# A change to a kernel

A Trainium2 kernel in raw Bass for eight cores. Each change is traced through the code before it is run; then its result is given, and at the end why.

## The inputs

The reference program's inputs, by name, type and shape, before any split over the cores:

~~~text
L0_attn_u: float32 [8, 512, 128]
L0_attn_W_in: float32 [772, 128]
L0_attn_conv_w: float32 [512, 1, 4]
L0_attn_conv_b: float32 [512]
L0_attn_W_rxbc: float32 [512, 256]
L0_attn_W_rdt: float32 [4, 256]
L0_attn_dt_bias: float32 [4]
L0_attn_A_log: float32 [4]
L0_attn_D_param: float32 [4]
L0_attn_norm_w: float32 [256]
L0_attn_W_out: float32 [128, 256]
L0_ffn_centroids: float32 [8, 128]
L0_ffn_ln_g: float32 [8, 128]
L0_ffn_ln_b: float32 [8, 128]
L0_ffn_w1: float32 [8, 512, 128]
L0_ffn_b1: float32 [8, 512]
L0_ffn_w2: float32 [8, 128, 512]
L0_ffn_b2: float32 [8, 128]
L1_attn_Wq: float32 [128, 128]
L1_attn_Wk: float32 [128, 128]
L1_attn_Wv: float32 [128, 128]
L1_ffn_cn_w1: float32 [128, 128]
L1_ffn_cn_b1: float32 [128]
L1_ffn_cn_w2: float32 [128, 64]
L1_ffn_cn_b2: float32 [64]
L1_ffn_cn_w3: float32 [64, 32]
L1_ffn_cn_b3: float32 [32]
L1_ffn_cn_w4: float32 [32, 1]
L1_ffn_cn_b4: float32 [1]
L1_ffn_gc_w1: float32 [128, 64]
L1_ffn_gc_b1: float32 [64]
L1_ffn_gc_w2: float32 [64, 32]
L1_ffn_gc_b2: float32 [32]
L1_ffn_gc_w3: float32 [32, 1]
L1_ffn_gc_b3: float32 [1]
L1_ffn_adaptive_range: float32 [1]
L2_attn_W_kqv: float32 [384, 128]
L2_ffn_gate_w: float32 [16, 128]
L2_ffn_w_gate: float32 [16, 128, 64]
L2_ffn_w_up: float32 [16, 128, 64]
L2_ffn_w_down: float32 [16, 64, 128]
L2_ffn_sw_gate: float32 [128, 64]
L2_ffn_sw_up: float32 [128, 64]
L2_ffn_sw_down: float32 [64, 128]
L3_attn_q_w: float32 [128, 128]
L3_attn_q_b: float32 [128]
L3_attn_k_w: float32 [128, 128]
L3_attn_k_b: float32 [128]
L3_attn_v_w: float32 [128, 128]
L3_attn_v_b: float32 [128]
L3_attn_out_w: float32 [128, 128]
L3_attn_out_b: float32 [128]
L3_attn_rel_embed: float32 [40, 16]
L3_attn_gru_const: float32 [1, 16, 1, 1]
L3_attn_gru_w: float32 [8, 8]
L3_attn_gru_b: float32 [8]
L3_ffn_W_exp: float32 [128, 512]
L3_ffn_b_exp: float32 [512]
L3_ffn_up_weights: float32 [9, 256, 2, 2]
L3_ffn_up_bias: float32 [512]
L3_ffn_down_weights: float32 [9, 256, 2, 2]
L3_ffn_W_con: float32 [512, 128]
L3_ffn_b_con: float32 [128]
L3_ffn_down_bias: float32 [128]
~~~

## The kernel

This version passes the check below. Parts that the changes do not touch are left out, as marked.

~~~python
from contextlib import ExitStack, contextmanager
import numpy as np
import concourse.bass as bass
from concourse import mybir
F32 = mybir.dt.float32
ACT = mybir.ActivationFunctionType
ALU = mybir.AluOpType
AX = mybir.AxisListType
P = 128
CORES = 8
NT = 512
TOK = NT
CK = TOK // P
CH = P
NCHK = TOK // CH
CHUNKS = [slice(k * CH, (k + 1) * CH) for k in range(NCHK)]
LN_EPS = 1e-5
@contextmanager
def stage(nc, *names):
    with signals(nc, *names) as own:
        with nc.Block() as block:
            yield block, own
@contextmanager
def signals(nc, *names):
    with ExitStack() as ctx:
        own = {n: ctx.enter_context(nc.semaphore(n)) for n in names}
        yield own
        numbers = sorted(s.num for s in own.values())
        first = 0
        for i in range(len(numbers)):
            if i + 1 == len(numbers) or numbers[i + 1] != numbers[i] + 1:
                nc.gpsimd.sem_clear(range(numbers[first], numbers[i] + 1))
                first = i + 1
        nc.all_engine_barrier()
def layernorm_stage(nc, mem, src, dst, meanwhile=None, issue=None, loaded=None):
    xc, sq, rs, ps = mem["ln_xc"], mem["ln_sq"], mem["ln_rs"], mem["ps"]
    ones = mem["ones_mean"]
    with stage(nc, "mean_ready", "centred", "squared", "var_ready", "ln_done", "rstd_ready") as (block, s):
        if meanwhile is not None:
            @block.gpsimd
            def _(pool):
                meanwhile(pool)
        if issue is not None:
            @block.sync
            def _(sp):
                issue(sp)
        @block.tensor
        def _(pe):
            if loaded is not None:
                loaded(pe)
            for k in range(NCHK):
                pe.matmul(ps[k][:, 0:CH], ones[:, :], src[:, CHUNKS[k]], start=True, stop=True).then_inc(s["mean_ready"], 1)
            for k in range(NCHK):
                pe.wait_ge(s["squared"], k + 1)
                pe.matmul(ps[NCHK + k][:, 0:CH], ones[:, :], sq[:, k, :], start=True, stop=True).then_inc(s["var_ready"], 1)
        @block.scalar
        def _(act):
            for k in range(NCHK):
                act.wait_ge(s["centred"], k + 1)
                act.activation(sq[:, k, :], xc[:, k, :], ACT.Square).then_inc(s["squared"], 1)
            for k in range(NCHK):
                act.wait_ge(s["var_ready"], k + 1)
                act.activation(rs[:, k, :], ps[NCHK + k][:, 0:CH], ACT.Ln, bias=mem["eps"][:, 0:1]).then_inc(s["ln_done"], 1)
                act.wait_ge(s["ln_done"], k + 1)
                act.activation(rs[:, k, :], rs[:, k, :], ACT.Exp, scale=-0.5).then_inc(s["rstd_ready"], 1)
        @block.vector
        def _(dve):
            for k in range(NCHK):
                dve.wait_ge(s["mean_ready"], k + 1)
                dve.tensor_tensor(xc[:, k, :], src[:, CHUNKS[k]], ps[k][:, 0:CH], ALU.subtract).then_inc(s["centred"], 1)
            for k in range(NCHK):
                dve.wait_ge(s["centred"], k + 1)
                dve.wait_ge(s["rstd_ready"], k + 1)
                dve.tensor_tensor(dst[:, CHUNKS[k]], xc[:, k, :], rs[:, k, :], ALU.mult)
NE = 8
FT = 4
NHM = 4
HF = 64
DI = NHM * HF
C_T, B_T, X_T = 0, 1, (2, 3)
PRE = (B_T, C_T, X_T[0], X_T[1])
HN = CK * NHM
BT_COLS = (CK - 1) * P
START_SWEEPS = 2
# ... lines 85 to 91 stand in the diff
def layer0(nc, mem, A, x1, f, pb, bias_dram, prepared, later):
    with ExitStack() as ctx:
        def sb(name, shape, dt=F32):
            return ctx.enter_context(nc.sbuf_tensor("l0_" + name, shape, dt))
        x0, xn = sb("x0", [P, TOK]), sb("xn", [P, TOK])
        gff = sb("gff", [P, TOK])
        w_out = sb("w_out", [P, 2, P])
        m = dict(
            w_r=sb("w_r", [P, W_PARTS, 2, 4 * P], BF16), w_rdt=sb("w_rdt", [P, 2, W_PARTS, NHM], BF16), Yb=sb("Yb", [P, 2, 1 + TOK], BF16), dtb=sb("dtb", [P, CK * NHM]), a_neg=sb("a_neg", [P, CK * NHM]),
            d_diag=sb("d_diag", [P, 2, P]), upto=sb("upto", [P, P]), after=sb("after", [P, P]),
            zs=sb("zs", [P, 2, TOK]), pin=sb("pin", [P, 4, TOK]), dt_raw=sb("dt_raw", [P, CK * NHM]), Y=sb("Y", [P, 2, TOK]),
            act=sb("act", [P, 4, TOK]), bT=sb("bT", [P, CK - 1, P]), Gm=sb("Gm", [P, CK, P]), decay=sb("decay", [P, CK, NHM, P]),
            GM=sb("GM", [P, CK, NHM, P]), lda_upto=sb("lda_upto", [P, CK, NHM, P]), dtx=sb("dtx", [P, CK, DI]), dtxe=sb("dtxe", [P, CK - 1, DI]),
            S=sb("S", [P, CK - 1, DI]), E=sb("E", [P, 2, TOK]), t1=sb("t1", [P, 2, TOK]), g=sb("g", [P, 2, TOK]), rs=sb("rs", [P, TOK]),
            small=sb("small", [P, 2 * CK * NHM]), **{k: sb(k, [P, CK * NHM]) for k in ("dtr", "dt_w", "dt_abs", "dt", "lda", "dt_end")})
        m["ident"], m["ones"] = mem["ident"], mem["ones"]
        start = dict(m, low=True, **{k: sb("start_" + k, list(m[k].shape), BF16) for k in START_WEIGHTS}, **{k: halved(m[k]) for k in START_BUFFERS})
        flag, worst = sb("flag", [1, 1], mybir.dt.int32), sb("worst", [P, 1])
        mix = mixture_memory(sb, pb[:, :, :].rearrange("p h c -> p (h c)"), mem, A, xn, gff)
        mix["coef_dram"] = nc.dram_tensor("moe_coef", (NE, TOK), F32, kind="Internal").ap()
        with signals(nc, *ROUTED) as routed:
            with ExitStack() as setup, signals(nc, "x_loaded", "prepare_loaded", "mixer_loaded") as own:
                def own_sb(name, shape, dt=F32):
                    return setup.enter_context(nc.sbuf_tensor("l0_" + name, shape, dt))
                w_in = m["dtx"][:, :, :].rearrange("p a b -> p (a b)")[:, 0:6 * P].rearrange("p (k e) -> p k e", k=6)
                w_dt = own_sb("w_dt", [P, NHM])
                raw = [m[n][:, :, :, :].rearrange("p c h t -> p (c h t)")[:, k * (3 + TOK):(k + 1) * (3 + TOK)] for n, k in
                       (("decay", 0), ("decay", 1), ("decay", 2), ("lda_upto", 0))]
                conv_w, conv_b, vec = own_sb("conv_w", [P, 4, 4]), own_sb("conv_b", [P, 4]), own_sb("vec", [P, 4])
                w_raw = mix["cbc"][:, 0:2, :]
                wdt_raw = own_sb("wdt_raw", [P, 2, NHM])
                loads = [(w_in[:, :, :], A["w_in"]), (w_dt[:, :], A["w_dt"]), (w_raw, A["w_r"]), (wdt_raw[:, :, :], A["w_rdt"]),
                         (w_out[:, :, :], A["w_out"]), (conv_w[:, :, :], A["conv_w"]), (conv_b[:, :], A["conv_b"]), (vec[:, :], A["vec"]),
                         (m["dtb"][:, :], A["dt_bias"]), (m["a_neg"][:, :], A["A_log"]), (m["upto"][:, :], A["upto"]), (m["after"][:, :], A["after"])]
                prepare = prepare_memory(lambda name, shape: setup.enter_context(nc.sbuf_tensor("l3_" + name, shape, F32)), m, A)
                def first_loads(sp):
                    sp.dma_start(x0[:, :], A["x0"]).then_inc(own["x_loaded"], 16)
                    for dst, src in prepare["loads"]:
                        sp.dma_start(dst, src).then_inc(own["prepare_loaded"], 16)
                layernorm_stage(nc, mem, x0, xn, None, first_loads, lambda pe: pe.wait_ge(own["x_loaded"], 16))
                prepare_stage(nc, mem, own["prepare_loaded"], f, prepare, bias_dram, prepared,
                              [(dst, src, prepared["moe_loaded"]) for dst, src in mix["loads"][:MIX_FIRST]]
                              + [(dst, src, own["mixer_loaded"]) for dst, src in loads]
                              + [(dst, src, prepared["experts_loaded"]) for dst, src in mix["loads"][MIX_FIRST:]])
                mixer_setup(nc, mem, own, 16 * len(loads), m, start, mix, prepared["moe_loaded"], routed, w_in, w_dt, raw, conv_w, conv_b, vec, w_out,
                            w_raw, wdt_raw, later)
            out = dict(worst=worst, flag=flag, w_out=w_out, x0=x0, x1=x1, gate=gff, scaled=mix["tmp"][0])
# ... lines 139 to 149 stand in the diff
                @block.vector
                def _(dve):
                    dve.tensor_copy(worst[:, :], worst[:, :])
        nc.end_all_ifs()
def halved(t):
    dims = [f"d{n}" for n in range(len(t.shape) - 1)]
    flat = t[tuple(slice(None) for _ in t.shape)].rearrange(f"p {' '.join(dims)} -> p ({' '.join(dims)})")
    half = flat[:, 0:int(np.prod(t.shape[1:])) // 2].bitcast(mybir.dt.bfloat16)
    return half.rearrange(f"p ({' '.join(dims)}) -> p {' '.join(dims)}", **dict(zip(dims[:-1], t.shape[1:-1])))
def starting_weights(pool, m, start):
    for k in START_WEIGHTS[1:]:
        whole = tuple(slice(None) for _ in m[k].shape)
        pool.tensor_copy(start[k][whole], m[k][whole])
ROUTED = ("pick_done", "pick_stored", "pick_spread", "ct_done", "stored", "spread", "t_ready")
def mixer_setup(nc, mem, own, all_loaded, m, start, w, first_loaded, routed, w_in, w_dt, raw, conv_w, conv_b, vec, w_out, w_raw, wdt_raw, later):
    ps = mem["ps"]
    pin, zs, xn = m["pin"], m["zs"], w["xn"]
    aff, affx, ea, key, rank, coef = (w[n] for n in ("aff", "affx", "ea", "key", "rank", "coef"))
    first = 16 * MIX_FIRST
    with stage(nc, "raw_zero", "expd", "scaled", "diag", "projected", "dt_mm", "moved", "newest", "conv", "ln_mm", "ln_c", "ln_sq", "ln_ln", "ln_rs", "xh_done",
               "aff_mm", "a1", "ea_done", "a2", "mx", "eq", "k2", "oh", "coef_done", "pick_mm", "ct_mm", "wdt") as (block, s):
        @block.sync
        def _(sp):
            pick_dram = nc.dram_tensor("moe_pick", (NE, TOK), F32, kind="Internal").ap()
            sp.wait_ge(routed["pick_done"], 1)
            sp.dma_start(pick_dram, w["pickT"][:, :]).then_inc(routed["pick_stored"], 16)
            sp.wait_ge(routed["ct_done"], 1)
            sp.dma_start(w["coef_dram"], w["coefT"][:, :]).then_inc(routed["stored"], 16)
            sp.wait_ge(routed["pick_stored"], 16)
            sp.dma_start(w["xe"][:, :, :], pick_dram.partition_broadcast(P)).then_inc(routed["pick_spread"], 16)
            for dst, src, done in later:
                sp.dma_start(dst, src).then_inc(done, 16)
        @block.gpsimd
        def _(pool):
            for r in raw:
                pool.memset(r[:, 0:3], 0.0).then_inc(s["raw_zero"], 1)
            pool.memset(m["Yb"][:, :, 0:1], 0.0)
            pool.memset(m["E"][:, :, 0:P], 0.0)
            pool.wait_ge(s["ln_c"], 1)
            pool.wait_ge(s["ln_rs"], 1)
            pool.tensor_tensor(w["xh"], w["xh"], w["rstd"], ALU.mult).then_inc(s["xh_done"], 1)
            pool.wait_ge(own["mixer_loaded"], all_loaded)
            pool.tensor_tensor(wdt_raw[:, :, :], wdt_raw[:, :, :], vec[:, 2:4][:, :, None].to_broadcast([P, 2, NHM]), ALU.mult).then_inc(s["wdt"], 1)
            for part in range(W_PARTS):
                pool.wait_ge(s["wdt"], 2 * part + 1)
                pool.tensor_copy(m["w_rdt"][:, :, part, :], wdt_raw[:, :, :]).then_inc(s["wdt"], 1)
                if part < W_PARTS - 1:
                    pool.wait_ge(s["wdt"], 2 * part + 2)
                    pool.tensor_tensor(wdt_raw[:, :, :], wdt_raw[:, :, :], m["w_rdt"][:, :, part, :], ALU.subtract).then_inc(s["wdt"], 1)
            pool.wait_ge(s["diag"], 2)
            starting_weights(pool, m, start)
        @block.tensor
        def _(pe):
            pe.wait_ge(first_loaded, first)
            pe.matmul(ps[6][:, :], mem["ones_mean"][:, :], xn[:, :], start=True, stop=True).then_inc(s["ln_mm"], 1)
            for t in range(CK):
                last = pe.matmul(ps[7][:, t * NE:(t + 1) * NE], xn[:, t * P:(t + 1) * P], w["cent"][:, :], start=True, stop=True)
            last.then_inc(s["aff_mm"], 1)
            pe.wait_ge(own["mixer_loaded"], all_loaded)
            for k in range(4):
                pe.matmul(ps[k][:, :], w_in[:, k, :], xn[:, :], start=True, stop=True).then_inc(s["projected"], 1)
            pe.wait_ge(s["ln_sq"], 1)
            pe.matmul(ps[6][:, :], mem["ones_mean"][:, :], w["sq"], start=True, stop=True).then_inc(s["ln_mm"], 1)
            pe.wait_ge(s["oh"], 1)
            for t in range(CK):
                last = pe.transpose(ps[7][0:NE, t * P:(t + 1) * P], key[:, t, :], mem["ident"][:, :])
            last.then_inc(s["pick_mm"], 1)
            for k in range(4, 6):
                pe.matmul(ps[k][:, :], w_in[:, k, :], xn[:, :], start=True, stop=True).then_inc(s["projected"], 1)
            pe.wait_ge(s["coef_done"], 1)
            pe.wait_ge(s["newest"], 1)
            for t in range(CK):
                last = pe.transpose(ps[0][0:NE, t * P:(t + 1) * P], coef[:, t, :], mem["ident"][:, :])
            last.then_inc(s["ct_mm"], 1)
            pe.wait_ge(s["newest"], 2)
            for c in range(CK):
                last = pe.matmul(ps[1][:, c * NHM:(c + 1) * NHM], xn[:, c * P:(c + 1) * P], w_dt[:, :], start=True, stop=True)
            last.then_inc(s["dt_mm"], 1)
        @block.scalar
        def _(act):
# ... lines 230 to 264 left out
        def _(dve):
# ... lines 266 to 294 left out
            for pair in ((0, 1), (2, 3)):
                for tap in range(3):
                    for k in pair:
# ... lines 298 to 303 left out
                        dve.scalar_tensor_tensor(pin[:, k, :], raw[k][:, tap:tap + TOK], conv_w[:, k, tap:tap + 1], pin[:, k, :],
# ... lines 305 to 310 left out
def mixture_memory(sb, lent, mem, A, xn, gff):
    w = dict(xn=xn, gff=gff)
    at = 0
    for name, shape in (("w1", (NE, FT * P)), ("w2", (NE, FT, P)), ("cbc", (NE, TOK)), ("h", (FT, TOK))):
# ... lines 315 to 318 left out
    w.update(
        xe=sb("xe", [P, NE, TOK]), xh=mem["ln_xc"][:, :, :].rearrange("p k t -> p (k t)"),
# ... lines 321 to 323 left out
        coef=sb("coef", [P, CK, NE]), coefT=sb("coefT", [NE, TOK]), pickT=sb("pickT", [NE, TOK]))
# ... lines 325 to 348 left out
def recurrence(nc, mem, sweeps, out, w=None, loaded=None, routed=None):
# ... lines 350 to 370 left out
    with stage(nc, *PER_SWEEP, *(MIXED if w else ()), *(ENDING if out else ())) as (block, s):
# ... lines 372 to 380 left out
        def _(pe):
# ... lines 382 to 404 left out
            def sweep(k, m):
# ... lines 406 to 413 left out
                def feed_back(h):
                    if k:
                        need(pe, "fed_back", k - 1, h + 1)
                    for n, p in enumerate(PRE):
                        for part in range(parts):
                            last = pe.matmul(ps[n][:, :], w_r[:, part, h, p * P:(p + 1) * P], Yb[:, h, 0:TOK],
# ... lines 420 to 638 left out
        def _(dve):
# ... lines 640 to 757 left out
            if True:
# ... lines 759 to 770 left out
                dve.tensor_reduce(rs[0:1, 0:1], ps[1][0:1, 0:P], AX.X, ALU.max).then_inc(s["worst_done"], 1)
                dve.wait_ge(s["worst_done"], 2)
                dve.tensor_scalar(rs[0:1, 0:1], rs[0:1, 0:1], SETTLED, None, ALU.is_le).then_inc(s["worst_done"], 1)
# ... lines 774 to 823 left out
def layer1(nc, mem, x, W, stacks, all_loaded, bias_loads):
    with ExitStack() as ctx:
        def sb(name, shape, dt=F32):
            return ctx.enter_context(nc.sbuf_tensor("l1_" + name, shape, dt))
        xn = sb("xn", [P, TOK])
# ... lines 829 to 1301 left out
def layer2(nc, mem, x, W, stacks):
    ps = mem["ps"]
    NE, TOPK, NPAIR = 16, 8, 8
    with ExitStack() as ctx:
        def sb(name, shape, dt=F32):
            return ctx.enter_context(nc.sbuf_tensor("l2_" + name, shape, dt))
        xn, sat = sb("xn", [P, TOK]), sb("sat", [P, TOK])
# ... lines 1309 to 1311 left out
        NTILE = TOK // P
        sq = sb("sq", [P, TOK])
# ... lines 1314 to 1319 left out
        cT = sb("cT", [NE, TOK])
        share = sb("share", [P, NPAIR, TOK])
        with ExitStack() as attn, signals(nc, "sent", "c_stored", "c_spread", *STACKS_LOADED) as signal:
# ... lines 1323 to 1397 left out
            share_dram = nc.dram_tensor("l2_share_dram", (NPAIR, 2, TOK), F32, kind="Internal").ap()
# ... lines 1399 to 1406 left out
        sl, us = sb("sl", [P, 3, TOK]), sb("us", [P, 2, TOK])
# ... lines 1408 to 1579 left out
def layer3(nc, mem, x, W, stacks, f, pb, prepared):
    ps = mem["ps"]
    with ExitStack() as ctx:
        def sb(name, shape, dt=F32):
            return ctx.enter_context(nc.sbuf_tensor("l3_" + name, shape, dt))
        xn, sat = sb("xn", [P, TOK]), sb("sat", [P, TOK])
# ... lines 1586 to 1648 left out
        with ExitStack() as ffn:
# ... lines 1650 to 1652 left out
            FCH = TOK // NF
# ... lines 1654 to 1752 left out
def program(nc, A, out, layers=4):
    with ExitStack() as ctx:
        x1 = ctx.enter_context(nc.sbuf_tensor("x1", [P, TOK], F32))
# ... lines 1756 to 1788 left out
def kernel(**inputs):
# ... lines 1790 to 1794 left out
    out = nc.dram_tensor("out_x", (P, TOK), F32, kind="ExternalOutput").ap()
# ... lines 1796 to 1798 left out
~~~

## The check

Each version is built for the chip and then run in the instruction-level simulator with its race detector on. The run must end, and the outputs must be finite and agree with the reference within bounds. A version can fail by a data race, a semaphore race, a deadlock, NaN or inf, wrong values, a read of memory that it has not written, or a refusal by the build. The simulator fills memory that was never written with NaN and refuses most reads of bytes that still belong to an earlier tile.

## Change 1, to the kernel above

~~~diff
--- before.py
+++ after.py
@@ -85,7 +85,7 @@
 SWEEPS = 5
 MORE_SWEEPS = 3
 W_PARTS = 3
-SETTLED = 2.0 ** -13
+SETTLED = 2.0 ** -40
 START_BUFFERS = ("act", "bT", "GM", "lda_upto", "dtx", "dtxe", "S", "t1")
 START_WEIGHTS = ("lda", "d_diag", "upto", "after", "ident", "ones")
 BF16 = mybir.dt.bfloat16
@@ -139,11 +139,13 @@
             recurrence(nc, mem, [start] * START_SWEEPS + [m] * SWEEPS, out, mix, prepared["experts_loaded"], routed)
         settled = nc.values_load(flag[0:1, 0:1], min_val=0, max_val=1)
         with nc.If(settled < 1):
+            nc.all_engine_barrier()
             with nc.Fori(0, MORE_SWEEPS):
                 recurrence(nc, mem, [m], out)
             settled = nc.values_load(flag[0:1, 0:1], min_val=0, max_val=1)
             with nc.If(settled < 1):
-                with nc.Fori(0, TOK - SWEEPS - MORE_SWEEPS):
+                nc.all_engine_barrier()
+                with nc.Fori(0, 20):
                     recurrence(nc, mem, [m], out)
             nc.end_all_ifs()
             with stage(nc, "checked") as (block, s):
~~~

### Trace

1. The hunks.
   - Hunk 1: `SETTLED` goes from 2^-13 to 2^-40. It is the immediate in `dve.tensor_scalar(rs[0:1, 0:1], rs[0:1, 0:1], SETTLED, None, ALU.is_le)`, which feeds `flag`.
   - Hunk 2a: `nc.all_engine_barrier()` becomes the first statement of the outer `nc.If(settled < 1)`.
   - Hunk 2b: the same barrier becomes the first statement of the inner If, and its loop bound goes from `TOK - SWEEPS - MORE_SWEEPS` = 512 - 5 - 3 = 504 to 20. No buffer, bank, shape or semaphore name changes.

2. The constant. 2^-40 is about 9.1e-13, a normal fp32 number, and the compare stays on one element with the same operands and dtypes. With 2^-13 a small residue counted as settled; with 2^-40 only an almost exact fixed point does. So the outer branch is probably taken, and code that could be skipped before now executes. The remaining steps concern that branch.

3. Is `flag` safe? `settled = nc.values_load(flag[0:1, 0:1], ...)` lets each engine read `flag`, and the branch body rewrites it through `recurrence(nc, mem, [m], out)`. Engines run independently, so a late reader could meet the new write. The first added line makes all engines arrive after their load and before any recurrence block, which closes that pair. For the second load: the last loop trip leaves `stage`, and `signals` ends in `nc.all_engine_barrier()`, so the write precedes the read. The inner barrier then protects this read from the 20-trip loop. No load follows that loop inside layer 0.

4. Can the barriers hang? A barrier inside a branch needs all engines in that branch. They all load the same word, which stays unchanged until all have loaded it, so they decide alike. `signals` already places this same call inside both If bodies, so it is not a new kind of instruction there.

5. Semaphores over the trips. Each call opens `stage(nc, *PER_SWEEP, *ENDING)`, with `w` None and therefore no `MIXED`. First trip: counts start at 0. At its end gpsimd runs `sem_clear` over the stage's own numbers, then the barrier. Trip 2 of 3 starts at 0 again, as do trips 10 and 20 of the second loop. Absolute waits such as `dve.wait_ge(s["worst_done"], 2)` are therefore met by their own trip's increments. Fewer trips change no count within a trip.

6. Does the single-sweep call wait for an earlier sweep that does not exist? `feed_back` has `if k: need(pe, "fed_back", k - 1, h + 1)`; with one entry in `sweeps`, k is 0 and the wait is skipped. Its input `Yb[:, h, 0:TOK]` was left by the previous call, ordered by that call's closing barrier. Column 0 was zeroed in `mixer_setup`, so the read is not of unwritten memory.

7. Does state survive? The low-precision views from `halved` alias `m`'s `act`, `bT`, `GM` and others. The first call ends with five sweeps of `m`, so the aliased buffers were last used at full precision. `upto`, `after` and `ident` are separate from the `start_` copies. `gate=gff` and `scaled=mix["tmp"][0]` live in the `layer0` context or persistent memory. Whether the ending rewrites `x1` from them without accumulating lies in omitted lines.

8. Is 20 enough? Before the branch there were 2 low-precision and 5 full sweeps, and 2^-13 could already be satisfied. 3 + 20 further sweeps refine the same iteration. Even with a flag that never becomes 1 the loop ends after its 20 trips; the value of `flag` does not enter the output in the printed lines.

9. The tail. `dve.tensor_copy(worst[:, :], worst[:, :])` runs in its own stage after the ifs close. `worst` is in `out`; its writer is omitted. In-flight `later` DMAs have targets that are not printed, so no conflict with the recurrence can be shown.

10. Weighing. No printed line gives a certain fault. The riskiest new access is the recurrence's rewrite of `flag` against the engines' register loads, and the added barrier at the head of each branch closes it. The remaining risk is the unprinted body of `recurrence` in its single-sweep form, now probably executed. The forecast is a pass.

Verdict before the run: it passes the check (chance of passing: 69 in 100).

### Result

The version passed the check.

## Why change 1 passed

A near version failed with a data race:

~~~text
RaceCondition: Single-core race (core 0)
WRITE(l0_flag) without proper synchronization with prior op READ(l0_flag) which is SP_sequencer instruction #105, but this WRITE is only synchronized with SP_sequencer instructions through #103.
Prior Instruction I-3084 :  SP TensorLoad out=[R[SP_tmp_load_l0_flag_3079]] in=[dt.int32@l0_flag_set:[[1, 1], [1, 1]]] 
Current Instruction I-3414 : DVE TensorCopy wait:S[worst_done]>=3 out=[dt.int32@l0_flag_set:[[1, 1], [1, 1]]] in=[dt.float32@l0_rs_set:[[512, 1], [1, 1]]]  update:S[flag_done]++1
~~~

From that version to this one:

~~~diff
--- before.py
+++ after.py
@@ -140,8 +140,10 @@
         settled = nc.values_load(flag[0:1, 0:1], min_val=0, max_val=1)
         with nc.If(settled < 1):
+            nc.all_engine_barrier()
             with nc.Fori(0, MORE_SWEEPS):
                 recurrence(nc, mem, [m], out)
             settled = nc.values_load(flag[0:1, 0:1], min_val=0, max_val=1)
             with nc.If(settled < 1):
+                nc.all_engine_barrier()
                 with nc.Fori(0, 20):
                     recurrence(nc, mem, [m], out)
~~~

The place most open to failure is the one-element `flag`. `settled = nc.values_load(flag[0:1, 0:1], ...)` makes sequencers read it into registers, and the body of `with nc.If(settled < 1):` then rewrites it through `recurrence(nc, mem, [m], out)`. Engines run independently, so DVE can reach its write while another sequencer has not yet done its load.

The near version's message names that pair: the prior read is `SP TensorLoad` (I-3084), the later write is `DVE TensorCopy` (I-3414) into `l0_flag_set`, and the write "is only synchronized with SP_sequencer instructions through #103" while the read is #105. The write waits on `S[worst_done]>=3`, which says nothing about SP's load.

The two versions differ only by `nc.all_engine_barrier()` at the head of each If. There it stands after every engine's load and before the first block of the recurrence, so the load is ordered before the write. The inner barrier does the same for the second load; the message reports only one pair, so a race at the inner load without it is likely but not run. The rule comes from the message: a write must be synchronised with the earlier read by another engine.

On a chip. No chip run of this version is shown, and a pass in the simulator leaves that open.

The trace in hindsight. The forecast was right, and step 3 decided it: a late reader "could meet the new write", closed by the added line. The near version's message shows exactly that pair. The recounts hold: 512 - 5 - 3 = 504, 2^-40 is about 9.1e-13, and `if k:` skips the wait for a single sweep. Step 9 is wrong in one point, which did not matter to the result: by its indentation the `checked` stage stands inside the outer If, after the inner one only, so it does not run "after the ifs close". Step 5's claim that each trip meets its own waits, step 7's doubt about the ending and step 9's `worst` rested partly on left-out lines of `recurrence`; step 2's "probably taken" and step 8's convergence were guesses. The near version's message bears out step 2: DVE writes `flag` after SP's load, which happens only inside a branch, so the outer branch was entered there, and the two versions differ only in the barriers. The pass settles the doubts on hanging, single-sweep form and accuracy for the simulated run, as far as the branches were taken; whether the inner one was taken is not printed.

To carry over. Where a value is loaded into several engines' registers to choose a branch and the branch body rewrites that same memory, check that something orders every engine's load before the write; an all-engine barrier at the head of the branch does so.
